# Four-layer graph network with GRU, attention, propagation and neighbour-order weighted aggregation

A Trainium2 kernel in raw Bass, and a series of changes to it. Each change is traced through the code, then its result is given.

The kernel runs four graph layers over 3327 nodes, padded to 26 row tiles of the adjacency matrix; eight tiles stay resident and eighteen stream through a three-slot ring in each pass. The tensor engine multiplies node features by adjacency tiles into four banks of `acc`, the scalar engine evacuates banks 0 and 2, the vector engine banks 1 and 3, and `wk` holds transposes and small products. A first block covers the two GRU passes and a one-hot form of the attention layer; if the tallied checks raise `flag`, `full_attention` computes the softmax row tile by row tile. A second block runs three propagation passes over squared adjacency and a last layer whose edge weights are powers of two written as 16-bit patterns in `w_chunk`. Explicit semaphores such as `tile_done`, `pass_act`, `pass_dve` and `chunk_done` order the engines.

## The inputs

The reference program's inputs, by name, type and shape:

~~~text
x: float32 [3327, 64]
adj: float32 [3327, 3327]
L0_gnn_W1: float32 [64, 64]
L0_gnn_wih1: float32 [192, 64]
L0_gnn_whh1: float32 [192, 64]
L0_gnn_bih1: float32 [192]
L0_gnn_bhh1: float32 [192]
L0_gnn_W2: float32 [64, 64]
L0_gnn_wih2: float32 [192, 64]
L0_gnn_whh2: float32 [192, 64]
L0_gnn_bih2: float32 [192]
L0_gnn_bhh2: float32 [192]
L1_gnn_W: float32 [64, 64]
L1_gnn_att_self: float32 [8, 8]
L1_gnn_att_neigh: float32 [8, 8]
L1_gnn_bias: float32 [8, 8]
L2_gnn_W0: float32 [64, 64]
L2_gnn_b0: float32 [64]
L2_gnn_W1: float32 [64, 64]
L2_gnn_b1: float32 [64]
L2_gnn_W2: float32 [64, 64]
L2_gnn_b2: float32 [64]
L3_gnn_weight: float32 [64, 64]
L3_gnn_bias: float32 [64]
~~~

## The kernel

This version passes the check below. Parts that the changes do not touch are left out, as marked.

~~~python
from contextlib import ExitStack
import concourse.bass as bass
from concourse import mybir
F32 = mybir.dt.float32
BF16 = mybir.dt.bfloat16
I32 = mybir.dt.int32
I16 = mybir.dt.int16
ALU = mybir.AluOpType
ACT = mybir.ActivationFunctionType
AX_X = mybir.AxisListType.X
P = 128
N = 3327
D = 64
HEADS = 8
HD = D // HEADS
TILES = (N + P - 1) // P
NP = TILES * P
PAIRS = TILES // 2
W = PAIRS * P
BANKS = 4
CH = W // BANKS
EPS = 1e-5
NEG = -1e10
SLOPE = 0.2
LEAD = 2.0 ** -22
MAX_NEIGH = 100
UP = 2.0 ** 27
PASS = "RRSSSRSSRSSSRSSRSSSRSSRSSS"
RESIDENT = PASS.count("R")
STREAMED = PASS.count("S")
RING = 3
PER_SLOT = STREAMED // RING
assert len(PASS) == TILES and STREAMED % RING == 0
RES_OF = {pos: PASS[:pos].count("R") for pos in range(TILES) if PASS[pos] == "R"}
STR_OF = {pos: PASS[:pos].count("S") for pos in range(TILES) if PASS[pos] == "S"}
POS_OF = {q: pos for pos, q in STR_OF.items()}
SLOTS = RESIDENT + RING
GRU_SLOTS = 7
W1_SLOT, WT1_SLOT, W2_SLOT, W3_SLOT = 0, 1, 2, 5
LATE_SLOTS = 6
def propagate(nc, x_nat, adj_t, adj_rows, gru_w, late_w, att_w, gru_b, row_b, out):
    scr_thr = nc.dram_tensor("scr_thr", [TILES, P], F32, kind="Internal").ap()
    scr_feats = nc.dram_tensor("scr_feats", [P, W], F32, kind="Internal").ap()
    scr_nei = nc.dram_tensor("scr_nei", [HEADS, NP], F32, kind="Internal").ap()
    with ExitStack() as ctx:
        def sb(name, shape, dt=F32):
            return ctx.enter_context(nc.sbuf_tensor(name, shape, dt))
        def sem(name):
            return ctx.enter_context(nc.semaphore(name))
# ... lines 50 to 78 left out
        acc = ctx.enter_context(nc.psum_tensor("acc", [P, BANKS, 512], F32))
        wk = ctx.enter_context(nc.psum_tensor("wk", [P, BANKS, 512], F32))
# ... lines 81 to 104 left out
        STAGES = ["ht0", "y0", "y1", "nat0", "ht1", "feats", "nat1", "ht3", "sup", "nat3"]
# ... lines 106 to 144 left out
        def wslot(s):
            return wts[:, s * P:(s + 1) * P]
        def blk(t, k):
            return t[:, k * P:(k + 1) * P]
        def bank_of(k):
            return wk[:, k // 4, (k % 4) * P:(k % 4 + 1) * P]
        def bank_cols(b):
            return b * 512, min((b + 1) * 512, W)
        def per_tile(t):
            return t.rearrange("p (t d) -> p t d", d=D)
        def slot_of(pos):
            return RES_OF[pos] if pos in RES_OF else RESIDENT + STR_OF[pos] % RING
        def tile_loaded(eng, p, pos):
            if pos in RES_OF:
                eng.wait_ge(res_loaded[RES_OF[pos]], 16)
            else:
                q = STR_OF[pos]
                eng.wait_ge(ring_loaded[q % RING], 16 * (p * PER_SLOT + q // RING + 1))
        def y_tile(t):
            return y[:, (t % PAIRS) * P + (t // PAIRS) * D:(t % PAIRS) * P + (t // PAIRS) * D + D]
        def part_tile(c, t):
            at = (t % PAIRS) * P + (t // PAIRS) * D
            return parts[:, c, at:at + D]
        def norm(dve, link, n, dst, tmp):
            def wide_of(t):
                return t.unsqueeze(2).to_broadcast([P, TILES, D])
# ... lines 171 to 174 left out
            link(dve.tensor_reduce(st_var[:, :], per_tile(tmp), AX_X, ALU.add))
            dve.tensor_scalar(st_var[:, :], st_var[:, :], 1.0 / D, EPS, ALU.mult, ALU.add).then_inc(var_ready, 1)
            dve.wait_ge(std_ready, n + 1)
            link(dve.reciprocal(st_std[:, :], st_std[:, :]))
# ... lines 179 to 181 left out
        with nc.Block() as block:
            @block.sync
            def _(sp):
                sp.dma_start(x[:, :], x_nat).then_inc(loaded, 16)
                sp.dma_start(wts[:, :], gru_w).then_inc(weights_loaded, 16)
                sp.dma_start(gb[:, :], gru_b).then_inc(weights_loaded, 16)
                sp.dma_start(rb[:, :], row_b.partition_broadcast(P)).then_inc(weights_loaded, 16)
                sp.dma_start(att_m[:, :], att_w).then_inc(weights_loaded, 16)
                for p in range(3):
                    for pos in range(TILES):
                        if pos in RES_OF:
                            if p == 0:
                                sp.dma_start(tiles[:, RES_OF[pos], :], adj_t[pos * P:(pos + 1) * P, :]
                                             ).then_inc(res_loaded[RES_OF[pos]], 16)
                            continue
                        q = STR_OF[pos]
                        before = (p, POS_OF[q - RING]) if q >= RING else (p - 1, POS_OF[q - RING + STREAMED])
                        if before[0] == 0:
                            sp.wait_ge(tile_done, before[1] + 1)
                            sp.wait_ge(dve_max, before[1] + 1)
                        elif before[0] == 1:
                            sp.wait_ge(tile_done, TILES + before[1] + 1)
                        elif before[0] == 2:
                            sp.wait_ge(near_done, before[1] + 1)
                        sp.dma_start(ring[:, q % RING, :], adj_t[pos * P:(pos + 1) * P, :]
                                     ).then_inc(ring_loaded[q % RING], 16)
            @block.gpsimd
            def _(pool):
                pool.memset(ident[:, :], 0.0).then_inc(built, 1)
                pool.memset(later[:, :], 1.0).then_inc(built, 1)
                pool.memset(ones[:, :], 1.0).then_inc(built, 1)
                pool.memset(onesf[:, :], 1.0).then_inc(built, 1)
                pool.memset(two[:, :], 2.0).then_inc(built, 1)
                pool.wait_ge(built, 5)
                pool.affine_select(out=ident[:, :], in_=ident[:, :], compare_op=ALU.not_equal, fill=1.0,
                                   base=0, pattern=[[-1, P]], channel_multiplier=1).then_inc(built, 1)
                pool.affine_select(out=later[:, :], in_=later[:, :], compare_op=ALU.is_gt, fill=0.0,
                                   base=0, pattern=[[-1, P]], channel_multiplier=1).then_inc(built, 1)
                pool.wait_ge(built, 7)
                pool.affine_select(out=later[:, :], in_=later[:, :], compare_op=ALU.not_equal, fill=-128.0,
                                   base=0, pattern=[[-1, P]], channel_multiplier=1).then_inc(built, 1)
                pool.wait_ge(gate_ps, 16)
                pool.dma_start(wts[:, 0:LATE_SLOTS * P], late_w).then_inc(late_loaded, 16)
                pool.wait_ge(thr_t_ready, 1)
                pool.dma_start(scr_thr, thr_t[:, :]).then_inc(thr_saved, 16)
                pool.wait_ge(thr_saved, 16)
                pool.dma_start(scr_thr[TILES - 1:TILES, P - 1:P], two[:, :]).then_inc(thr_saved, 16)
                pool.wait_ge(thr_saved, 32)
                pool.wait_ge(max_red, 7)
                pool.dma_start(thr[:, :], scr_thr.rearrange("(o t) p -> o (t p)", o=1).partition_broadcast(P)
                               ).then_inc(thr_loaded, 16)
                pool.wait_ge(by_act["feats"], 2)
                pool.wait_ge(by_dve["feats"], 2)
                pool.dma_start(scr_feats, h_nat).then_inc(feats_saved, 16)
            @block.scalar
            def _(act):
                def stage(s, dst):
                    for b in (0, 2):
                        act.wait_ge(in_psum[s], b + 1)
                        c0, c1 = bank_cols(b)
                        act.copy(dst[:, c0:c1], wk[:, b, 0:c1 - c0]).then_inc(by_act[s], 1)
                def std(n):
                    act.wait_ge(var_ready, n + 1)
                    act.activation(st_std[:, :], st_var[:, :], ACT.Sqrt).then_inc(std_ready, 1)
                def pass_out(p):
                    act.wait_ge(tile_done, (p + 1) * TILES)
                    for b in (0, 2):
                        act.copy(m_f[:, b * CH:(b + 1) * CH], acc[:, b, 0:CH]).then_inc(pass_act, 1)
                def tanh(l, b):
                    act.wait_ge(q_done, 4 * l + b + 1)
                    act.activation(gate_buf[:, 0, b % 2, :], gate_buf[:, 0, b % 2, :], ACT.Tanh,
                                   bias=gb[:, 6 * l + 2:6 * l + 3]).then_inc(n_done, 1)
                std(0)
                stage("ht0", ht)
                stage("y0", y)
                for l in range(2):
                    pass_out(l)
                    for b in range(BANKS):
                        g = wk if b % 2 == 0 else acc
                        act.wait_ge(gate_ps, 16 * l + 4 * b + 1)
                        if b >= 2:
                            act.wait_ge(ht_done, 4 * l + b - 1)
                        elif l == 1:
                            act.wait_ge(ht_done, 4)
                        act.activation(gate_buf[:, 0, b % 2, :], g[:, 0, 0:CH], ACT.Sigmoid,
                                       bias=gbs[:, 3 * l:3 * l + 1]).then_inc(act_step, 1)
                        act.wait_ge(gate_ps, 16 * l + 4 * b + 2)
                        act.activation(gate_buf[:, 1, b % 2, :], g[:, 1, 0:CH], ACT.Sigmoid,
                                       bias=gbs[:, 3 * l + 1:3 * l + 2]).then_inc(rz_done, 1)
                        if b:
                            tanh(l, b - 1)
                    tanh(l, BANKS - 1)
                    if l == 0:
                        stage("y1", y)
                std(1)
                stage("ht1", ht)
                stage("feats", h_nat)
                act.wait_ge(by_act["feats"], 2)
                act.wait_ge(by_dve["feats"], 2)
                act.copy(parts[:, 0, :], h_nat).then_inc(part_act, 1)
                act.wait_ge(part_dve, 1)
                act.copy(parts[:, 1, :], spare).then_inc(part_act, 1)
                for pos in RES_OF:
                    act.wait_ge(near_done, pos + 1)
                    act.activation(tiles[:, RES_OF[pos], :], tiles[:, RES_OF[pos], :], ACT.Square
                                   ).then_inc(res_squared, 1)
                pass_out(2)
                stage("nat1", ht)
            @block.vector
            def _(dve):
                steps = [0]
                def link(ins):
                    steps[0] += 1
                    ins.then_inc(dve_step, 1)
                    dve.wait_ge(dve_step, steps[0])
                def stage(s, dst):
                    for b in (1, 3):
                        dve.wait_ge(in_psum[s], b + 1)
                        c0, c1 = bank_cols(b)
                        dve.tensor_copy(dst[:, c0:c1], wk[:, b, 0:c1 - c0]).then_inc(by_dve[s], 1)
                def pass_out(p):
                    dve.wait_ge(tile_done, (p + 1) * TILES)
                    for b in (1, 3):
                        dve.tensor_copy(m_f[:, b * CH:(b + 1) * CH], acc[:, b, 0:CH]).then_inc(pass_dve, 1)
                dve.wait_ge(loaded, 16)
                norm(dve, link, 0, h_nat, y)
# ... lines 308 to 321 left out
                for l in range(2):
                    pass_out(l)
                    def finish(b):
                        cols = ht[:, b * CH:(b + 1) * CH]
                        n_, z_, d_ = (gate_buf[:, v, b % 2, :] for v in range(3))
                        dve.wait_ge(n_done, 4 * l + b + 1)
                        link(dve.tensor_tensor(d_, cols, n_, ALU.subtract))
                        link(dve.tensor_tensor(d_, d_, z_, ALU.mult))
                        link(dve.tensor_tensor(d_, d_, n_, ALU.add))
                        dve.tensor_scalar(cols, d_, 0.0, None, ALU.max).then_inc(ht_done, 1)
                    for b in range(BANKS):
                        g = wk if b % 2 == 0 else acc
                        r_ = gate_buf[:, 0, b % 2, :]
                        dve.wait_ge(rz_done, 4 * l + b + 1)
                        dve.wait_ge(gate_ps, 16 * l + 4 * b + 4)
                        link(dve.scalar_tensor_tensor(r_, g[:, 2, 0:CH], gb[:, 6 * l + 5:6 * l + 6], r_,
                                                      ALU.add, ALU.mult))
                        dve.tensor_tensor(r_, g[:, 3, 0:CH], r_, ALU.add).then_inc(q_done, 1)
                        if b:
                            finish(b - 1)
                    finish(BANKS - 1)
                    if l == 0:
# ... lines 344 to 350 left out
                        dve.wait_ge(max_red, 7)
                        dve.tensor_scalar(row_thr[:, :], row_max[:, :], -LEAD, None, ALU.add).then_inc(thr_ready, 1)
                        dve.wait_ge(thr_tps, 1)
                        dve.tensor_copy(thr_t[:, :], wk[0:TILES, 3, 0:P]).then_inc(thr_t_ready, 1)
# ... lines 355 to 363 left out
                dve.wait_ge(wa_ps, 1)
                dve.tensor_copy(att_wa[:, :], acc[:, 3, 0:4 * HEADS]).then_inc(wa_ready, 1)
                dve.wait_ge(part_act, 1)
                dve.wait_ge(by_dve["feats"], 2)
# ... lines 368 to 371 left out
                dve.wait_ge(att_ps, 1)
                dve.tensor_copy(att_nat[:, :], acc[:, 0, 0:CH]).then_inc(att_ready, 1)
                dve.wait_ge(thr_loaded, 16)
                dve.wait_ge(feats_saved, 16)
                dve.wait_ge(part_dve, 2)
                for pos in range(TILES):
# ... lines 378 to 380 left out
                    dve.scalar_tensor_tensor(half_tile[pos % 2], tiles[:, slot_of(pos), :], 1.0, thr[:, :],
                                             ALU.mult, ALU.is_ge, accum_out=near[:, pos:pos + 1]
                                             ).then_inc(near_done, 1)
                dve.wait_ge(near_done, TILES)
# ... lines 385 to 390 left out
                dve.wait_ge(tally_ready, 5)
                link(dve.tensor_scalar(tally[:, 2:3], tally[:, 2:3], 1.0, None, ALU.is_gt))
                link(dve.tensor_scalar(tally[:, 3:4], tally[:, 3:4], 0.0, None, ALU.is_lt))
                link(dve.tensor_scalar(tally[:, 4:5], tally[:, 4:5], 32.0, None, ALU.is_gt))
                link(dve.tensor_scalar(tally[:, 5:6], tally[:, 5:6], -32.0, None, ALU.is_lt))
                dve.tensor_reduce(tally[:, 1:2], tally[:, 2:6], AX_X, ALU.add).then_inc(tally_ready, 1)
                pass_out(2)
                dve.wait_ge(tally_ps, 1)
                link(dve.tensor_scalar(verdict[:, 0:1], acc[0:1, 3, 0:1], float(N), None, ALU.not_equal))
                link(dve.tensor_tensor(verdict[:, 1:2], acc[0:1, 3, 1:2], verdict[:, 0:1], ALU.add))
                dve.tensor_scalar(flag[:, :], verdict[:, 1:2], 1.0, None, ALU.min).then_inc(flag_ready, 1)
                stage("nat1", ht)
                dve.wait_ge(flag_ready, 1)
                base_steps[0] = steps[0]
            @block.tensor
            def _(pe):
                def transposes(s, src):
                    for k in range(PAIRS):
                        mm = pe.transpose(bank_of(k), blk(src, k), ident[:, :])
                        if k % 4 == 3 or k == PAIRS - 1:
                            mm.then_inc(in_psum[s], 1)
                def to_natural(s, slot):
                    for k in range(PAIRS):
                        mm = pe.matmul(bank_of(k), blk(ht, k), wslot(slot), start=True, stop=True)
                        if k % 4 == 3 or k == PAIRS - 1:
                            mm.then_inc(in_psum[s], 1)
                def evacuated(s):
                    pe.wait_ge(by_act[s], 2)
                    pe.wait_ge(by_dve[s], 2)
                def tile_product(pos, stationary, tile, first, last):
                    for n, w in enumerate(stationary):
                        for b in range(BANKS):
                            for h in range(2):
                                mm = pe.matmul(acc[h * D:(h + 1) * D, b, 0:CH], w,
                                               tile[:, h * W + b * CH:h * W + (b + 1) * CH],
                                               start=first and n == 0, stop=last and n == len(stationary) - 1)
                    mm.then_inc(tile_done, 1)
                def row_maxima(g0):
                    n = min(4, TILES - g0)
                    if g0 >= 4 * BANKS:
                        pe.wait_ge(max_red, g0 // 4 - BANKS + 1)
                    for t in range(g0, g0 + n):
                        mm = pe.transpose(wk[:, g0 // 4 % BANKS, (t - g0) * P:(t - g0 + 1) * P],
                                          blk(thr, t), ident[:, :])
                    mm.then_inc(max_ps, 1)
                pe.wait_ge(built, 8)
                pe.wait_ge(h_ready, 1)
                transposes("ht0", h_nat)
                pe.wait_ge(weights_loaded, 64)
                evacuated("ht0")
                to_natural("y0", 0)
                evacuated("y0")
                for l in range(2):
                    for pos in range(TILES):
                        tile_loaded(pe, l, pos)
                        tile_product(pos, [y_tile(pos)], tiles[:, slot_of(pos), :], pos == 0, pos == TILES - 1)
                        if l == 1 and pos in (1, 4, 7, 10, 13, 16, 19):
                            row_maxima(4 * ((pos - 1) // 3))
                        if l == 1 and pos == 22:
                            pe.wait_ge(thr_ready, 1)
                            pe.transpose(wk[0:TILES, 3, 0:P], row_thr[:, :], ident[:, :]).then_inc(thr_tps, 1)
                    pe.wait_ge(pass_act, 2 * l + 2)
                    pe.wait_ge(pass_dve, 2 * l + 2)
                    if l == 1:
                        pe.wait_ge(thr_t_ready, 1)
                    for b in range(BANKS):
                        g = wk if b % 2 == 0 else acc
                        m_, h_ = m_f[:, b * CH:(b + 1) * CH], ht[:, b * CH:(b + 1) * CH]
                        if b >= 2:
                            pe.wait_ge(rz_done, 4 * l + b - 1)
                            pe.wait_ge(q_done, 4 * l + b - 1)
                        s = GRU_SLOTS * l + 1
                        pe.matmul(g[:, 0, 0:CH], wslot(s + 3), h_, start=True, stop=False)
                        pe.matmul(g[:, 0, 0:CH], wslot(s), m_, start=False, stop=True).then_inc(gate_ps, 1)
                        pe.matmul(g[:, 1, 0:CH], wslot(s + 4), h_, start=True, stop=False)
                        pe.matmul(g[:, 1, 0:CH], wslot(s + 1), m_, start=False, stop=True).then_inc(gate_ps, 1)
                        pe.matmul(g[:, 2, 0:CH], wslot(s + 5), h_, start=True, stop=True).then_inc(gate_ps, 1)
                        pe.matmul(g[:, 3, 0:CH], wslot(s + 2), m_, start=True, stop=True).then_inc(gate_ps, 1)
                    pe.wait_ge(ht_done, 4 * l + 4)
                    if l == 0:
# ... lines 471 to 475 left out
                pe.wait_ge(late_loaded, 16)
                pe.matmul(acc[:, 3, 0:4 * HEADS], wslot(WT1_SLOT), att_m[:, :], start=True, stop=True
                          ).then_inc(wa_ps, 1)
                evacuated("ht1")
                to_natural("feats", W1_SLOT)
                pe.wait_ge(wa_ready, 1)
                for k in range(PAIRS):
                    mm = pe.matmul(acc[:, 0, k * 4 * HEADS:(k + 1) * 4 * HEADS], blk(ht, k), att_wa[:, :],
                                   start=True, stop=True)
                mm.then_inc(att_ps, 1)
# ... lines 486 to 488 left out
                for pos in range(TILES):
                    pe.wait_ge(near_done, pos + 1)
                    tile_product(pos, [part_tile(c, pos) for c in range(3)], half_tile[pos % 2],
                                 pos == 0, pos == TILES - 1)
                pe.wait_ge(pass_act, 6)
                pe.wait_ge(pass_dve, 6)
                pe.wait_ge(tally_ready, 6)
                pe.matmul(acc[0:1, 3, 0:2], onesf[:, :], tally[:, 0:2], start=True, stop=True).then_inc(tally_ps, 1)
                transposes("nat1", m_f)
        need_full = nc.values_load(flag[0:1, 0:1], min_val=0, max_val=1)
        with nc.If(need_full != 0):
            full_attention(nc, dict(ring=ring, feats=h_nat, att_nat=att_nat[:, :], out_nat=ht, acc=acc, wk=wk,
                                    ident=ident, small=tally), adj_rows, scr_feats, scr_nei)
        nc.end_ifs()
        with nc.Block() as block:
            @block.sync
            def _(sp):
                with sp.Fori(0, 3) as l:
                    for q in range(STREAMED):
                        if q >= RING:
                            sp.wait_ge(tile_done, TILES * l + 3 * TILES + POS_OF[q - RING] + 1)
                        else:
                            sp.wait_ge(tile_done, TILES * l + 2 * TILES + POS_OF[q - RING + STREAMED] + 1)
                        t = POS_OF[q]
                        sp.dma_start(ring[:, q % RING, :], adj_t[t * P:(t + 1) * P, :]
                                     ).then_inc(ring_loaded[q % RING], 16)
                for q in range(TILES):
                    s = q % SLOTS
                    if q < SLOTS:
                        last = max(pos for pos in range(TILES) if slot_of(pos) == s)
                        sp.wait_ge(tile_done, 5 * TILES + last + 1)
                    else:
                        sp.wait_ge(mask_ready, q - SLOTS + 1)
                    t = TILES - 1 - q
                    sp.dma_start(tiles[:, s, :], adj_t[t * P:(t + 1) * P, :]).then_inc(l3_loaded[s], 16)
                sp.wait_ge(x_dve, 4)
                sp.dma_start(out, x[:, :]).then_inc(out_done, 16)
                sp.wait_ge(out_done, 16)
            @block.scalar
            def _(act):
                def std(n):
                    act.wait_ge(var_ready, n + 1)
                    act.activation(st_std[:, :], st_var[:, :], ACT.Sqrt).then_inc(std_ready, 1)
                std(2)
                with act.Fori(0, 3) as l:
                    for q in range(STREAMED):
                        act.wait_ge(ring_loaded[q % RING], 16 * PER_SLOT * l + 16 * (3 * PER_SLOT + q // RING + 1))
                        act.activation(ring[:, q % RING, :], ring[:, q % RING, :], ACT.Square).then_inc(squared, 1)
                    act.wait_ge(tile_done, TILES * l + 4 * TILES)
                    for b in (0, 2):
                        act.copy(m_f[:, b * CH:(b + 1) * CH], acc[:, b, 0:CH]).then_inc(pass_act, 1)
                std(3)
                for b in (0, 2):
                    act.wait_ge(in_psum["ht3"], b + 1)
                    c0, c1 = bank_cols(b)
                    act.copy(ht[:, c0:c1], wk[:, b, 0:c1 - c0]).then_inc(by_act["ht3"], 1)
                for b in (0, 2):
                    act.wait_ge(in_psum["sup"], b + 1)
                    c0, c1 = bank_cols(b)
                    act.mul(h_nat[:, c0:c1], wk[:, b, 0:c1 - c0], UP).then_inc(by_act["sup"], 1)
                act.wait_ge(by_act["sup"], 2)
                act.wait_ge(by_dve["sup"], 2)
                act.copy(parts[:, 0, :], h_nat).then_inc(part_act, 1)
                act.wait_ge(part_dve, 3)
                act.copy(parts[:, 1, :], spare).then_inc(part_act, 1)
                for n in range(BANKS * TILES):
                    act.wait_ge(count_ps, n + 1)
                    if n >= 4:
                        act.wait_ge(chunk_done, n - 3)
                    act.activation(w_chunk[:, n % 4, :, :].bitcast(I16), wk[:, 2 * (n % 2):2 * (n % 2) + 2, 0:CH],
                                   ACT.Relu, scale=-128.0, bias=wbias[:, :]).then_inc(w_ready, 1)
                act.wait_ge(chunk_done, BANKS * TILES)
                for b in (0, 2):
                    act.copy(m_f[:, b * CH:(b + 1) * CH], acc[:, b, 0:CH]).then_inc(pass_act, 1)
            @block.vector
            def _(dve):
                steps = [base_steps[0]]
                def link(ins):
                    steps[0] += 1
                    ins.then_inc(dve_step, 1)
                    dve.wait_ge(dve_step, steps[0])
                def rows(i, tiles_):
                    return rb[:, i * D:(i + 1) * D].unsqueeze(1).to_broadcast([P, tiles_, D])
                link(dve.memset(wbias[:, :], 128.0 * (MAX_NEIGH - 128)))
                link(dve.tensor_tensor(per_tile(ht[:, :]), per_tile(ht[:, :]), rows(0, TILES), ALU.add))
                link(dve.scalar_tensor_tensor(x[:, :], ht[:, :], 0.0, x[:, :], ALU.max, ALU.add))
                norm(dve, link, 2, y, h_nat)
                with dve.Fori(0, 3) as l:
                    dve.wait_ge(tile_done, TILES * l + 4 * TILES)
                    for b in (1, 3):
                        dve.tensor_copy(m_f[:, b * CH:(b + 1) * CH], acc[:, b, 0:CH]).then_inc(pass_dve, 1)
                    for b in range(BANKS):
                        c0, c1 = bank_cols(b)
                        dve.wait_ge(lin_ps, BANKS * l + b + 1)
                        dve.tensor_tensor(per_tile(y[:, c0:c1]), per_tile(wk[:, b, 0:c1 - c0]),
                                          rb[:, bass.ds(D * l + D, D)].unsqueeze(1).to_broadcast([P, (c1 - c0) // D, D]),
                                          ALU.add).then_inc(lin_done, 1)
                dve.wait_ge(lin_done, 3 * BANKS)
# ... lines 587 to 592 left out
                for b in (1, 3):
                    dve.wait_ge(in_psum["sup"], b + 1)
                    c0, c1 = bank_cols(b)
                    dve.tensor_scalar(h_nat[:, c0:c1], wk[:, b, 0:c1 - c0], UP, None, ALU.mult
                                      ).then_inc(by_dve["sup"], 1)
                dve.wait_ge(part_act, 3)
                dve.wait_ge(by_dve["sup"], 2)
                dve.tensor_tensor(spare, h_nat, parts[:, 0, :], ALU.subtract).then_inc(part_dve, 1)
                dve.wait_ge(part_act, 4)
                link(dve.tensor_tensor(spare, spare, parts[:, 1, :], ALU.subtract))
                dve.tensor_copy(parts[:, 2, :], spare).then_inc(part_dve, 1)
                dve.wait_ge(part_dve, 4)
                for q in range(TILES):
                    dve.wait_ge(l3_loaded[q % SLOTS], 16 * (q // SLOTS + 1))
                    if q >= 2:
                        dve.wait_ge(count_ps, BANKS * (q - 1))
                    dve.tensor_scalar(half_tile[q % 2], tiles[:, q % SLOTS, :], 0.0, None, ALU.not_equal
                                      ).then_inc(mask_ready, 1)
                    dve.wait_ge(mask_ready, q + 1)
                    if q == TILES - 1:
                        continue
                    if q:
                        dve.wait_ge(count_ps, BANKS * q)
                        dve.wait_ge(sum_ready, q)
                        dve.tensor_tensor(later_sum[(q + 1) % 2], later_sum[q % 2], half_tile[q % 2], ALU.add
                                          ).then_inc(sum_ready, 1)
                    else:
                        dve.tensor_copy(later_sum[1], half_tile[0]).then_inc(sum_ready, 1)
                link(dve.tensor_tensor(per_tile(x[:, :]), per_tile(x[:, :]), rows(4, TILES), ALU.add))
                dve.wait_ge(chunk_done, BANKS * TILES)
                for b in (1, 3):
                    dve.tensor_copy(m_f[:, b * CH:(b + 1) * CH], acc[:, b, 0:CH]).then_inc(pass_dve, 1)
                for b in range(BANKS):
                    dve.wait_ge(in_psum["nat3"], b + 1)
                    c0, c1 = bank_cols(b)
                    dve.tensor_tensor(x[:, c0:c1], wk[:, b, 0:c1 - c0], x[:, c0:c1], ALU.add).then_inc(x_dve, 1)
            @block.tensor
            def _(pe):
                def transposes(s, src):
                    for k in range(PAIRS):
                        mm = pe.transpose(bank_of(k), blk(src, k), ident[:, :])
                        if k % 4 == 3 or k == PAIRS - 1:
                            mm.then_inc(in_psum[s], 1)
                pe.wait_ge(h_ready, 3)
                pe.wait_ge(res_squared, RESIDENT)
                with pe.Fori(0, 3) as l:
                    for pos in range(TILES):
                        if pos in STR_OF:
                            pe.wait_ge(squared, STREAMED * l + STR_OF[pos] + 1)
                        for b in range(BANKS):
                            for h in range(2):
                                mm = pe.matmul(acc[h * D:(h + 1) * D, b, 0:CH], y_tile(pos),
                                               tiles[:, slot_of(pos), h * W + b * CH:h * W + (b + 1) * CH],
                                               start=pos == 0, stop=pos == TILES - 1)
                        mm.then_inc(tile_done, 1)
                    pe.wait_ge(pass_act, 2 * l + 8)
                    pe.wait_ge(pass_dve, 2 * l + 8)
                    for k in range(PAIRS):
                        mm = pe.matmul(bank_of(k), blk(m_f, k), wts[:, bass.ds(P * l + P * W2_SLOT, P)],
                                       start=True, stop=True)
                        if k % 4 == 3 or k == PAIRS - 1:
# ... lines 654 to 665 left out
                def counts(n):
# ... lines 667 to 672 left out
                    for h in range(2):
                        cols = slice(h * W + b * CH, h * W + (b + 1) * CH)
                        mm = pe.matmul(wk[:, 2 * (n % 2) + h, 0:CH], later[:, :], half_tile[q % 2][:, cols],
                                       start=True, stop=q == 0)
                    if q:
                        for h in range(2):
                            cols = slice(h * W + b * CH, h * W + (b + 1) * CH)
                            mm = pe.matmul(wk[:, 2 * (n % 2) + h, 0:CH], ones[:, :], later_sum[q % 2][:, cols],
                                           start=False, stop=True)
                    mm.then_inc(count_ps, 1)
                def product(n):
                    q, b = n // BANKS, n % BANKS
                    pe.wait_ge(w_ready, n + 1)
                    for c in range(3):
                        for h in range(2):
                            mm = pe.matmul(acc[h * D:(h + 1) * D, b, 0:CH], part_tile(c, TILES - 1 - q),
                                           w_chunk[:, n % 4, h, :], start=q == 0 and c == 0,
                                           stop=q == TILES - 1 and c == 2)
                    mm.then_inc(chunk_done, 1)
                for n in range(BANKS * TILES + 2):
                    if n < BANKS * TILES:
                        counts(n)
                    if n >= 2:
                        product(n - 2)
                pe.wait_ge(pass_act, 14)
                pe.wait_ge(pass_dve, 14)
                transposes("nat3", m_f)
def full_attention(nc, b, adj_rows, scr_feats, scr_nei):
    a_row, u, e_t = (b["ring"][:, i, :] for i in range(3))
    feats, att, out_nat = b["feats"], b["att_nat"], b["out_nat"]
    acc, wk, ident, small = b["acc"], b["wk"], b["ident"], b["small"]
    groups = [(g, min(4, TILES - g)) for g in range(0, TILES, 4)]
    G = len(groups)
    with ExitStack() as ctx:
        def sem(name):
            return ctx.enter_context(nc.semaphore(name))
# ... lines 709 to 711 left out
        nei_loaded = sem("nei_loaded")
        mask_step = sem("mask_step")
        score_step = sem("score_step")
        score_ready = sem("score_ready")
        exp_ready = sem("exp_ready")
        trans_ps = sem("trans_ps")
        trans_out = sem("trans_out")
        head_ps = sem("head_ps")
        head_step = sem("head_step")
        head_done = sem("head_done")
        mx, nmx, z, rz = (small[:, i:i + 1] for i in range(4))
        with nc.Block() as block:
            @block.gpsimd
            def _(pool):
                src = att.rearrange("p (k f s h) -> p k f s h", k=PAIRS, f=2, s=2)
                dst = scr_nei.rearrange("h (f k p) -> h p f k", f=2, p=P)
                for half in range(2):
                    for h in range(HEADS):
                        pool.dma_start(dst[h, :, half, :], src[:, :, half, 1, h], allow_slow_non_contiguous=True
                                       ).then_inc(nei_saved, 16)
            @block.sync
            def _(sp):
                sp.dma_start(feats, scr_feats).then_inc(feats_back, 16)
                sp.wait_ge(nei_saved, 16 * 2 * HEADS)
                with sp.Fori(0, TILES) as t:
                    sp.wait_ge(head_done, HEADS * t)
                    sp.dma_start(a_row, adj_rows[bass.ds(t * P, P), :]).then_inc(row_loaded, 16)
                    with sp.Fori(0, HEADS) as h:
                        sp.wait_ge(head_ps, HEADS * t + h)
                        sp.dma_start(u, scr_nei[bass.ds(h, 1), :].partition_broadcast(P)
                                     ).then_inc(nei_loaded, 16)
            @block.vector
            def _(dve):
                with dve.Fori(0, 2) as half:
                    with dve.Fori(0, PAIRS) as k:
                        t = half * PAIRS + k
                        dve.wait_ge(row_loaded, 16 * t + 16)
                        dve.tensor_scalar(a_row, a_row, -1.0, 1.0, ALU.mult, ALU.add).then_inc(mask_step, 1)
                        dve.wait_ge(mask_step, 3 * t + 1)
                        dve.tensor_scalar(a_row, a_row, NEG, None, ALU.mult).then_inc(mask_step, 1)
                        dve.wait_ge(mask_step, 3 * t + 2)
                        dve.memset(a_row[:, N:NP], -3e38).then_inc(mask_step, 1)
                        with dve.Fori(0, HEADS) as h:
                            n = t * HEADS + h
                            own = att[:, bass.ds(k * (4 * HEADS) + half * (2 * HEADS) + h, 1)]
                            dve.wait_ge(nei_loaded, 16 * n + 16)
                            dve.tensor_scalar(u, u, own, None, ALU.add).then_inc(score_step, 1)
                            dve.wait_ge(score_step, 4 * n + 1)
                            dve.scalar_tensor_tensor(u, u, SLOPE, u, ALU.mult, ALU.max).then_inc(score_step, 1)
                            dve.wait_ge(mask_step, 3 * t + 3)
                            dve.wait_ge(score_step, 4 * n + 2)
                            dve.tensor_tensor(u, u, a_row, ALU.add).then_inc(score_step, 1)
                            dve.wait_ge(score_step, 4 * n + 3)
                            dve.tensor_reduce(mx, u, AX_X, ALU.max).then_inc(score_step, 1)
                            dve.wait_ge(score_step, 4 * n + 4)
                            dve.tensor_scalar(nmx, mx, -1.0, None, ALU.mult).then_inc(score_ready, 1)
                            for i, (g, m) in enumerate(groups):
                                dve.wait_ge(trans_ps, G * n + i + 1)
                                dve.tensor_copy(e_t[:, g * P:(g + m) * P], wk[:, i % BANKS, 0:m * P]
                                                ).then_inc(trans_out, 1)
                            dve.wait_ge(head_ps, n + 1)
                            dve.reciprocal(rz, z).then_inc(head_step, 1)
                            dve.wait_ge(head_step, n + 1)
                            dve.tensor_scalar(out_nat[:, bass.ds(k * P + half * D + h * HD, HD)], acc[:, 0, 0:HD],
                                              rz, None, ALU.mult).then_inc(head_done, 1)
            @block.scalar
            def _(act):
                with act.Fori(0, TILES * HEADS) as n:
                    act.wait_ge(score_ready, n + 1)
                    act.activation(u, u, ACT.Exp, bias=nmx, accum_out=z).then_inc(exp_ready, 1)
            @block.tensor
            def _(pe):
                pe.wait_ge(feats_back, 16)
                with pe.Fori(0, TILES) as t:
                    with pe.Fori(0, HEADS) as h:
                        n = t * HEADS + h
                        pe.wait_ge(exp_ready, n + 1)
                        for i, (g, m) in enumerate(groups):
                            if i >= BANKS:
                                pe.wait_ge(trans_out, G * n + i - BANKS + 1)
                            for c in range(g, g + m):
                                mm = pe.transpose(wk[:, i % BANKS, (c - g) * P:(c - g + 1) * P],
                                                  u[:, c * P:(c + 1) * P], ident[:, :])
                            mm.then_inc(trans_ps, 1)
                        pe.wait_ge(trans_out, G * n + G)
                        for c in range(TILES):
                            at = (c % PAIRS) * P + (c // PAIRS) * D
                            mm = pe.matmul(acc[:, 0, 0:HD], e_t[:, c * P:(c + 1) * P],
                                           feats[:, bass.ds(h * HD + at, HD)], start=c == 0, stop=c == TILES - 1)
                        mm.then_inc(head_ps, 1)
def kernel(**inputs):
    import numpy as np
# ... lines 804 to 806 left out
    def natural(m):
        full = np.zeros((NP, D), m.dtype)
        full[:N] = m
        return np.ascontiguousarray(full.reshape(2, PAIRS, P, D).transpose(2, 1, 0, 3).reshape(P, W))
    def padded(m):
        full = np.zeros((NP, NP), m.dtype)
        full[:N, :N] = m
        return full
    def diagonal(m):
        r, c = m.shape
        full = np.zeros((2 * r, 2 * c), m.dtype)
        full[:r, :c] = m
        full[r:, c:] = m
        return full
    def gru(l):
        wih, whh = a[f"L0_gnn_wih{l}"], a[f"L0_gnn_whh{l}"]
        return [diagonal(a[f"L0_gnn_W{l}"])] + [diagonal(w[g * D:(g + 1) * D].T) for w in (wih, whh) for g in range(3)]
    def columns(l):
        b = [a[f"L0_gnn_{n}{l}"].reshape(3, D) for n in ("bih", "bhh")]
        return [np.concatenate([v[g], v[g]]) for v in b for g in range(3)]
    att = np.zeros((D, 2 * HEADS), np.float32)
    for h in range(HEADS):
        att[h * HD:(h + 1) * HD, h] = a["L1_gnn_att_self"][h]
        att[h * HD:(h + 1) * HD, HEADS + h] = a["L1_gnn_att_neigh"][h]
    late = [diagonal(a["L1_gnn_W"]), diagonal(a["L1_gnn_W"].T)] + [diagonal(a[f"L2_gnn_W{i}"].T) for i in range(3)] \
        + [diagonal(a["L3_gnn_weight"])]
# ... lines 833 to 845 left out
    args = [nc.dram_tensor(k, v.shape, mybir.dt.from_np(v.dtype), kind="ExternalInput").ap() for k, v in arrays.items()]
    out = nc.dram_tensor("out", (P, W), F32, kind="ExternalOutput").ap()
# ... lines 848 to 851 left out
~~~

## The check

Each version is built for the chip and then run in the instruction-level simulator with its race detector on. The run must end, and the outputs must be finite and agree with the reference within bounds. A version can fail by a data race (a PSUM bank conflict among them), a semaphore race, a deadlock, NaN or inf, wrong values, a read of memory that it has not written, or a refusal by the build. The simulator fills memory that was never written with NaN and refuses most reads of bytes that still belong to an earlier tile.

## Change 1, to the kernel above

~~~diff
--- before.py
+++ after.py
@@ -433,7 +433,7 @@
                         mm = pe.transpose(wk[:, g0 // 4 % BANKS, (t - g0) * P:(t - g0 + 1) * P],
                                           blk(thr, t), ident[:, :])
                     mm.then_inc(max_ps, 1)
-                pe.wait_ge(built, 8)
+                pe.wait_ge(built, 6)
                 pe.wait_ge(h_ready, 1)
                 transposes("ht0", h_nat)
                 pe.wait_ge(weights_loaded, 64)
@@ -559,7 +559,7 @@
                                    ACT.Relu, scale=-128.0, bias=wbias[:, :]).then_inc(w_ready, 1)
                 act.wait_ge(chunk_done, BANKS * TILES)
                 for b in (0, 2):
-                    act.copy(m_f[:, b * CH:(b + 1) * CH], acc[:, b, 0:CH]).then_inc(pass_act, 1)
+                    act.mul(m_f[:, b * CH:(b + 1) * CH], acc[:, b, 0:CH], 1.0 / UP).then_inc(pass_act, 1)
             @block.vector
             def _(dve):
                 steps = [base_steps[0]]
@@ -621,7 +621,8 @@
                 link(dve.tensor_tensor(per_tile(x[:, :]), per_tile(x[:, :]), rows(4, TILES), ALU.add))
                 dve.wait_ge(chunk_done, BANKS * TILES)
                 for b in (1, 3):
-                    dve.tensor_copy(m_f[:, b * CH:(b + 1) * CH], acc[:, b, 0:CH]).then_inc(pass_dve, 1)
+                    dve.tensor_scalar(m_f[:, b * CH:(b + 1) * CH], acc[:, b, 0:CH], 1.0 / UP, None, ALU.mult
+                                      ).then_inc(pass_dve, 1)
                 for b in range(BANKS):
                     dve.wait_ge(in_psum["nat3"], b + 1)
                     c0, c1 = bank_cols(b)
~~~

The tensor engine's first wait on built drops from 8 to 6, and both engines that copy the last acc into m_f now multiply it by 1.0 / UP. Two things are to be checked: whether ident is complete whenever built has reached 6, and whether the sums in acc still carry the factor UP from h_nat after the product with w_chunk.

Five memsets raise `built` to 5, and `pool.wait_ge(built, 5)` holds the selects until then. The select on `ident` is issued next, the one on `later` after it. By the Trainium skill's "GPSIMD Engine Reference", each Q7 core goes on to the next instruction only after its share of the last, and an instruction completes when all eight cores are done. The `later` select cannot complete first, so `built` at 6 includes a finished `ident`.

`h_nat` is scaled by `UP`, 2^27, and the three `parts` add up to it. For an edge with L later neighbours, `later` and `ones` put L - 128 into `wk`. The `ACT.Relu` line gives -128(L - 128) - 3584 = 128(100 - L). Stored through `.bitcast(I16)` and read as bfloat16 with seven mantissa bits, this is exponent field 100 - L, the weight 2^(-27-L).

The product in `acc` is therefore h·2^(-L), already free of `UP`. The new multiplications leave 2^-27 of it in all four column groups of `m_f`, and the final add into `x` loses the aggregate in every output.

Verdict: it gives wrong values.

Result: the version gave wrong values.

~~~text
output 0 (3327, 64): relative error 3.870e-02 (under 2e-2 is asked for); farthest at (3102, 34): -4.726891040802002 for -2.4933457374572754
~~~

## Change 2, to the kernel above

~~~diff
--- before.py
+++ after.py
@@ -758,7 +758,6 @@
                             dve.tensor_scalar(u, u, own, None, ALU.add).then_inc(score_step, 1)
                             dve.wait_ge(score_step, 4 * n + 1)
                             dve.scalar_tensor_tensor(u, u, SLOPE, u, ALU.mult, ALU.max).then_inc(score_step, 1)
-                            dve.wait_ge(mask_step, 3 * t + 3)
                             dve.wait_ge(score_step, 4 * n + 2)
                             dve.tensor_tensor(u, u, a_row, ALU.add).then_inc(score_step, 1)
                             dve.wait_ge(score_step, 4 * n + 3)
~~~

The change removes, from the per-head loop of full_attention, the vector engine's wait for the third mask_step increment of each row tile. Two things are to be checked: whether the memset of a_row[:, N:NP] has landed before the tensor_tensor that adds a_row to u reads it, and whether the next load of a_row stays ordered after that memset.

In tile t, `dve.memset(a_row[:, N:NP], -3e38)` writes one column, 3327. For head 0, n = 8t, the vector engine then runs a `tensor_scalar` on `u`, waits for `score_step` 4n+1, runs a `scalar_tensor_tensor`, and waits for 4n+2 before `dve.tensor_tensor(u, u, a_row, ALU.add)`. Its queue is strict FIFO, and the Trainium skill's "VectorE: DVE Perf Modes" states that one intervening Vector op removes the stale same-engine read. Two ops stand between here, both confirmed complete, so the column has landed. Heads 1 to 7 read it after still more ops.

The load of `a_row` for tile t+1 stands behind `head_done` at 8t+8. Each head raises that count once, in its closing `tensor_scalar`, which the vector engine reaches only after waiting for `score_step` 4n+3, the finished read of `a_row`. Eight such heads put the memset and all eight reads before the load. The sync engine uses no `mask_step` wait, and the memset still supplies the third increment, so `dve.wait_ge(mask_step, 3 * t + 1)` in the next tile keeps its meaning.

Verdict: it passes the check.

Result: the version passed the check.

## Change 3, to the kernel above

~~~diff
--- before.py
+++ after.py
@@ -734,14 +734,15 @@
                 sp.dma_start(feats, scr_feats).then_inc(feats_back, 16)
                 sp.wait_ge(nei_saved, 16 * 2 * HEADS)
                 with sp.Fori(0, TILES) as t:
-                    sp.wait_ge(head_done, HEADS * t)
+                    sp.wait_ge(head_done, HEADS * t + 1)
                     sp.dma_start(a_row, adj_rows[bass.ds(t * P, P), :]).then_inc(row_loaded, 16)
                     with sp.Fori(0, HEADS) as h:
-                        sp.wait_ge(head_ps, HEADS * t + h)
+                        sp.wait_ge(head_done, HEADS * t + h + 1)
                         sp.dma_start(u, scr_nei[bass.ds(h, 1), :].partition_broadcast(P)
                                      ).then_inc(nei_loaded, 16)
             @block.vector
             def _(dve):
+                dve.memset(rz, 0.0).then_inc(head_done, 1)
                 with dve.Fori(0, 2) as half:
                     with dve.Fori(0, PAIRS) as k:
                         t = half * PAIRS + k
~~~

The vector engine now opens with a memset of rz that increments head_done, and the sync engine gates its loads of a_row and u on head_done counts raised by one. Two things are to be checked: whether head_done reaches each awaited count without needing the load behind that wait, and whether all earlier accesses to u and a_row have finished at that count.

`dve.memset(rz, 0.0)` is the vector engine's first op in this block and stands behind no wait, so `head_done` reaches 1 without any load. Each head n = 8t + h adds one in its closing `tensor_scalar`; the memset and heads 0 to n-1 make n+1. The load of `u` for head n waits for `HEADS * t + h + 1`, which is n+1, and the load of `a_row` for tile t waits for 8t+1. Each needs only earlier heads. The largest wait is 208, against 209 increments.

Before head n-1 closes, the vector engine has waited for `score_step` 4(n-1)+4, so its accesses to `u` and its read of `a_row` are finished. It has also waited for every `trans_ps` group of that head; those transposes follow `exp_ready`, so the `Exp` write and the tensor engine's reads of `u` are over. At the awaited counts both buffers are free.

`rz` is column 3 of `tally`. The reduction over `tally[:, 2:6]` raised `tally_ready` to 6, which the tensor engine awaited before `tally_ps`, and the vector engine awaited that.

Verdict: it passes the check.

Result: the version passed the check.

## Change 4, to the kernel above

~~~diff
--- before.py
+++ after.py
@@ -621,7 +621,8 @@
                 link(dve.tensor_tensor(per_tile(x[:, :]), per_tile(x[:, :]), rows(4, TILES), ALU.add))
                 dve.wait_ge(chunk_done, BANKS * TILES)
                 for b in (1, 3):
-                    dve.tensor_copy(m_f[:, b * CH:(b + 1) * CH], acc[:, b, 0:CH]).then_inc(pass_dve, 1)
+                    dve.tensor_scalar(m_f[:, b * CH:(b + 1) * CH], acc[:, b, 0:CH], 1.0 / UP, None, ALU.mult
+                                      ).then_inc(pass_dve, 1)
                 for b in range(BANKS):
                     dve.wait_ge(in_psum["nat3"], b + 1)
                     c0, c1 = bank_cols(b)
~~~

The vector engine's last copies from acc into m_f, for banks 1 and 3, become multiplications by 1.0 / UP. Two things are to be checked: whether the columns of m_f from banks 0 and 2 carry the same scale as those from banks 1 and 3, and whether the bit patterns in w_chunk leave the factor UP in acc to be divided out.

The scalar engine still runs `act.copy` on `acc` for b in (0, 2), while the vector engine multiplies b in (1, 3) by `1.0 / UP`, which is 2^-27. With `CH` = 416, columns 0 to 415 and 832 to 1247 of `m_f` hold `acc` itself, and columns 416 to 831 and 1248 to 1663 hold 2^-27 of it. The two groups differ in scale, and block 3, columns 384 to 511, mixes both before `transposes("nat3", m_f)`.

Which group is right follows from `w_chunk`. An edge with L later neighbours has L - 128 in `wk`, since the diagonal of `later` is -128. With scale -128 and bias 128·(100 - 128) = -3584, the activation writes 128(100 - L) through `.bitcast(I16)`. As bfloat16 bits this is exponent field 100 - L with zero mantissa, the value 2^(-27-L).

The parts of `h_nat` carry 2^27, so `acc` holds h·2^(-L) with no factor left. In the columns from banks 1 and 3 the aggregate shrinks to 2^-27 of its size, and the final `tensor_tensor` adds almost nothing to `x` for those nodes.

Verdict: it gives wrong values.

Result: the version gave wrong values.

~~~text
output 0 (3327, 64): relative error 2.736e-02 (under 2e-2 is asked for); farthest at (3102, 34): -4.726891040802002 for -2.4933457374572754
~~~
